# A change to a kernel

A Trainium2 kernel in raw Bass. Each change is traced through the code before it is run; then its result is given, and at the end why.

## The inputs

From the reference program:

~~~python
kernel_name = 'mk_vit_tower_d2_tok_img1024_r4_81aaeb'
~~~

The reference program's inputs, by name, type and shape:

~~~text
x: float32 [128, 3, 64, 64]
L0_tok_W: float32 [256, 768]
L0_tok_b: float32 [256]
L0_tok_pos_emb: float32 [16, 256]
L0_attn_W_uv: float32 [256, 512]
L0_attn_W_o: float32 [256, 256]
L0_attn_rpe_in_w: float32 [1, 32]
L0_attn_rpe_hid_w: float32 [3, 32, 32]
L0_attn_rpe_ln_g: float32 [3, 32]
L0_attn_rpe_ln_b: float32 [3, 32]
L0_attn_rpe_out_w: float32 [32, 256]
L0_attn_decay_gamma: float32 [256]
L0_ffn_U1: float32 [256, 64]
L0_ffn_V1: float32 [64, 1024]
L0_ffn_b1: float32 [1024]
L0_ffn_U2: float32 [1024, 64]
L0_ffn_V2: float32 [64, 256]
L0_ffn_b2: float32 [256]
L1_attn_W_attn: float32 [256, 768]
L1_attn_b_attn: float32 [768]
L1_attn_W_proj: float32 [256, 256]
L1_attn_b_proj: float32 [256]
L1_attn_score_gain: float32 []
L1_ffn_w_gate: float32 [1024, 256]
L1_ffn_w_up: float32 [1024, 256]
L1_ffn_w_down: float32 [256, 1024]
~~~

## The kernel

This version passes the check below. Parts that the changes do not touch are left out, as marked.

~~~python
import math
from contextlib import ExitStack
import concourse.bass as bass
from concourse import mybir
from concourse.alu_op_type import AluOpType as ALU
F32 = mybir.dt.float32
BF16 = mybir.dt.bfloat16
ACT = mybir.ActivationFunctionType
AX = mybir.AxisListType
ADD_OVER_PARTITIONS = bass.bass_isa.ReduceOp.add
P = 128
IMAGES, SEQ = 128, 16
TOKENS = IMAGES * SEQ
HID = 256
CT = HID // P
PDIM = 768
PK = PDIM // P
CHUNK = 256
TT = CHUNK // P
IPT = P // SEQ
NCHUNK = TOKENS // CHUNK
GROUP = 4
PASSES = NCHUNK // GROUP
FEAT, RPE_LAYERS = 32, 3
RANK, DFF = 64, 1024
FF = DFF // P
HALF = 512
HEADS, HD = 16, 16
HPC = P // HD
EPS = 1e-5
ATT_EPS = 1e-6
LOWER = 0.99
QCLIP = 1e-5
ROUND = 1.5 * 2.0 ** 23
SCHEDULE = [(w.rstrip("0123456789").rstrip("."), int(w[-1])) for w in """
    patch.0 patch.1 turn0.0 patch.2 uv.0 turn0.1 patch.3 turn0.2 uv.1 conv.0 turn0.3 uv.2 uv.3
    wo.0 conv.1 turn1.0 wo.1 u1.0 conv.2 turn1.1 ffn.0 u1.1 ffn.1 v2.0 wo.2 conv.3 v2.1 wo.3
    ternary.0
    turn2.0 turn1.2 qk.0 turn2.1 u1.2 turn1.3 vv.0 qk.1 ffn.2 scores.0 u1.3 vv.1 scores.1 sums.0
    ffn.3 spread.0 sums.1 v2.2 av.0 spread.1 v2.3 proj.0 av.1 proj.1
    turn2.2 turn3.0 qk.2 turn2.3 gate.0 vv.2 qk.3 quant.0 scores.2 turn3.1 vv.3 turn4.0 scores.3
    sums.2 gate.1 down.0 quant.1 sums.3 spread.2 turn4.1 spread.3 av.2 down.1 av.3 proj.2 proj.3
    turn3.2 turn3.3 gate.2 quant.2 turn4.2 gate.3 down.2 quant.3 turn4.3 down.3
""".split()]
BANKS = {
# ... lines 46 to 52 left out
class Ring:
    def __init__(self, nc, ctx, name, size):
        self.size = size
        self.bank = [ctx.enter_context(nc.psum_tensor(f"{name}{i}", [P, HALF], F32)) for i in range(size)]
        self.ready = ctx.enter_context(nc.semaphore(f"{name}_ready"))
        self.out = ctx.enter_context(nc.semaphore(f"{name}_out"))
        self.place, self.uses = {}, 0
        for stage, c in SCHEDULE:
            self.place[stage, c] = self.uses
            self.uses += BANKS.get(stage, {}).get(name, 0)
        assert self.uses % size == 0
    def at(self, stage, c, k=0):
        return self.bank[(self.place[stage, c] + k) % self.size]
    def count(self, it, stage, c, k=0):
        return it * self.uses + self.place[stage, c] + k + 2
    def free(self, it, stage, c, k=0):
        return it * self.uses + max(self.place[stage, c] + k - self.size + 1, 0) + 1
def positions(*stages):
    return {s: n for n, s in enumerate(s for s in SCHEDULE if s[0] in stages)}
def per_image(ap):
    return ap.rearrange("p (b s) -> p b s", s=SEQ)
def vit_tower(nc, x, w_patch, pos, b_patch, w_uv, w_o, rpe_in, rpe_hid, rpe_g, rpe_b, rpe_out,
              decay, u1, v1, b1, u2, v2, b2, w_qkv, b_qk, b_v, w_proj, b_proj, gain, w_gate, w_up,
              w_down, ident, image_of, causal, index, out):
    with ExitStack() as ctx:
        def sb(name, shape, dt=F32):
            return ctx.enter_context(nc.sbuf_tensor(name, shape, dt))
        def sem(name):
            return ctx.enter_context(nc.semaphore(name))
        wp_sb = sb("wp_sb", [P, PK, HID])
        posb = sb("posb", [P, HID])
        bpatch_sb = sb("bpatch_sb", [P, HID])
# ... lines 85 to 100 left out
        id_sb = sb("id_sb", [P, P])
        id_bf = sb("id_bf", [P, P], BF16)
        image_sb = sb("image_sb", [P, IPT])
        causal_sb = sb("causal_sb", [P, SEQ])
        half_pow = sb("half_pow", [P, TT])
        round_sb = sb("round_sb", [P, 1])
        eps_sb = sb("eps_sb", [P, TT])
        index_sb = sb("index_sb", [SEQ, 1])
        rin_sb = sb("rin_sb", [SEQ, FEAT])
        rg_sb = sb("rg_sb", [SEQ, RPE_LAYERS, FEAT])
        rb_sb = sb("rb_sb", [SEQ, RPE_LAYERS, FEAT])
        rhid_sb = sb("rhid_sb", [FEAT, RPE_LAYERS, FEAT])
        rout_sb = sb("rout_sb", [FEAT, HID])
        rh = sb("rh", [SEQ, FEAT])
        rz = sb("rz", [SEQ, FEAT])
        rstats = sb("rstats", [SEQ, 6])
        rmv = sb("rmv", [SEQ, 2])
        rve = sb("rve", [SEQ, 1])
        rrstd = sb("rrstd", [SEQ, 1])
        rhT = sb("rhT", [FEAT, SEQ])
        decay_sb = sb("decay_sb", [P, CT])
        gamma = sb("gamma", [P, CT, SEQ])
        gamma_step = sb("gamma_step", [P, CT, 1])
        taps = sb("taps", [P, CT, SEQ])
# ... lines 125 to 142 left out
        qT = [sb(f"qT{i}", [P, CT, CHUNK]) for i in range(2)]
# ... lines 144 to 147 left out
        q_blocks = sb("q_blocks", [P, CT, HPC, CHUNK])
        att_blocks = sb("att_blocks", [P, TT, IPT, HID])
        s_abs = [sb(f"s_abs{i}", [P, TT, HID]) for i in range(2)]
        att = [sb(f"att{i}", [P, TT, HID]) for i in range(2)]
# ... lines 152 to 167 left out
        rows = Ring(nc, ctx, "rows", 2)
        turned = Ring(nc, ctx, "turned", 2)
        wide = Ring(nc, ctx, "wide", 4)
        x_landed = [sem(f"x_landed{i}") for i in range(2)]
        wp_landed = sem("wp_landed")
        small_landed = sem("small_landed")
        mix_landed = sem("mix_landed")
# ... lines 175 to 177 left out
        cleared = sem("cleared")
        blocks_cleared = sem("blocks_cleared")
        tap_vec = sem("tap_vec")
        tap_act = sem("tap_act")
        tap_pe = sem("tap_pe")
        tap_pool = sem("tap_pool")
# ... lines 184 to 186 left out
        tern_done = sem("tern_done")
# ... lines 188 to 192 left out
        conv_out = sem("conv_out")
        q_landed = sem("q_landed")
# ... lines 195 to 200 left out
        att_landed = sem("att_landed")
# ... lines 202 to 204 left out
        vec_chain = sem("vec_chain")
        out_landed = [sem(f"out_landed{i}") for i in range(GROUP)]
        NORM = positions("patch", "wo", "v2", "proj")
        TURN = positions("turn0", "turn1", "turn2", "turn3")
        BIAS = positions("turn1", "turn2")
        ORDER = {s: positions(s) for s in ("conv", "qk", "scores", "spread", "quant", "sums")}
        VEC_CHAIN_PER_PASS = 244
        def nth(it, table, stage, c, step=1):
            return (it * len(table) + table[stage, c] + 1) * step
        MLP_LOADS, QKV_LOADS = 16 * 7, 16 * 6
        def tap_vec_norm(layer, step):
            return 1 + 6 * layer + (2, 5, 6)[step]
        x_ch = x.rearrange("n p k t -> n p (k t)")
# ... lines 218 to 220 left out
        def _(sp):
            def load_x(chunk, c):
                sp.dma_start(xT[c % 2][:, :, :].rearrange("p k t -> p (k t)"),
                             x_ch[bass.ds(chunk, 1), :, :].rearrange("n p f -> p (n f)")).then_inc(x_landed[c % 2], 16)
            for c in range(GROUP):
                sp.sem_inc(out_landed[c], 1)
            sp.dma_start(wp_sb[:, :, :], w_patch).then_inc(wp_landed, 16)
            load_x(0, 0)
            sp.dma_start(posb[:, :], pos).then_inc(wp_landed, 16)
            sp.dma_start(bpatch_sb[:, :], b_patch).then_inc(wp_landed, 16)
            load_x(1, 1)
            sp.dma_start(wuv_sb[:, :, :], w_uv).then_inc(mix_landed, 16)
            sp.dma_start(wo_sb[:, :, :], w_o).then_inc(mix_landed, 16)
            def one_pass(it, last):
                for stage, c in SCHEDULE:
                    if stage == "patch" and c < 2:
                        sp.wait_ge(rows.ready, rows.count(it, "patch", c))
                        load_x(it * GROUP + c + 2, c)
                    elif stage == "patch" and not last:
                        sp.wait_ge(rows.ready, rows.count(it, "patch", c))
                        load_x(it * GROUP + c + 2, c)
                    elif stage == "qk":
                        sp.wait_ge(blocks_cleared, 1)
                        sp.wait_ge(wide.out, wide.count(it, "qk", c, 1))
                        if c:
                            sp.wait_ge(wide.ready, wide.count(it, "scores", c - 1))
                        for g in range(HPC):
                            p = slice(g * HD, (g + 1) * HD)
                            sp.dma_start(q_blocks[p, :, g, :], qT[c % 2][p, :, :]).then_inc(q_landed, 16)
                    elif stage == "spread":
                        sp.wait_ge(blocks_cleared, 2)
                        sp.wait_ge(rows.out, rows.count(it, "spread", c))
                        if c:
                            sp.wait_ge(turned.ready, turned.count(it, "av", c - 1))
                        for b in range(IPT):
                            p = slice(b * SEQ, (b + 1) * SEQ)
                            sp.dma_start(att_blocks[p, :, b, :], att[c % 2][p, :, :]).then_inc(att_landed, 16)
                    elif stage == "down":
                        sp.wait_ge(rows.out, rows.count(it, "down", c))
                        sp.dma_start(out_ch[bass.ds(it * GROUP + c, 1), :, :, :].rearrange("n p t c -> p (n t) c"),
                                     h[c][:, :, :]).then_inc(out_landed[c], 16)
            with sp.Fori(0, PASSES - 1) as it:
                one_pass(it, last=False)
            one_pass(PASSES - 1, last=True)
            for c in range(GROUP):
                sp.wait_ge(out_landed[c], 16 * PASSES + 1)
        @block.gpsimd
        def _(pool):
            pool.memset(half_pow[:, :], -0.5).then_inc(cleared, 1)
            pool.memset(round_sb[:, :], ROUND).then_inc(cleared, 1)
            pool.memset(eps_sb[:, :], EPS).then_inc(cleared, 1)
            for i in range(2):
                pool.wait_ge(cleared, 3 + i)
                pool.memset(low[i][RANK:RANK + 1, :], 1.0).then_inc(cleared, 1)
            for layer in range(RPE_LAYERS):
                pool.wait_ge(cleared, 5)
                pool.wait_ge(tap_vec, tap_vec_norm(layer, 0))
                pool.tensor_tensor(rve[:, :], rmv[:, 1:2], eps_sb[0:SEQ, 0:1], ALU.add).then_inc(tap_pool, 1)
                pool.wait_ge(tap_pool, 2 * layer + 1)
                pool.tensor_tensor(rrstd[:, :], rve[:, :], half_pow[0:SEQ, 0:1], ALU.pow).then_inc(tap_pool, 1)
            for i in range(2):
                for e in range(2):
                    pool.memset(k_par[e][i][:, :, :], 0.0).then_inc(cleared, 1)
                    pool.memset(v_par[e][i][:, :, :], 0.0).then_inc(cleared, 1)
            with pool.Fori(0, PASSES) as it:
                for stage, c in SCHEDULE:
                    if (stage, c) in NORM:
                        pool.wait_ge(var_ready, nth(it, NORM, stage, c))
                        pool.tensor_tensor(ve[c][:, :], mv[c][:, :, 1], eps_sb[:, :], ALU.add).then_inc(var_eps, 1)
                        pool.wait_ge(var_eps, nth(it, NORM, stage, c))
                        pool.tensor_tensor(rstd[c][:, :], ve[c][:, :], half_pow[:, :], ALU.pow).then_inc(rstd_ready, 1)
                    elif stage in ("turn1", "turn2"):
                        pool.wait_ge(z_ready, nth(it, TURN, stage, c))
                        if stage == "turn1":
                            pool.wait_ge(mlp_landed, MLP_LOADS)
                        else:
                            pool.wait_ge(qkv_landed, QKV_LOADS)
                        bias = b2_sb if stage == "turn1" else bproj_sb
                        pool.tensor_tensor(h[c][:, :, :], h[c][:, :, :],
                                           bias[:, None, :].to_broadcast([P, TT, HID]), ALU.add).then_inc(biased, 1)
                    elif stage == "ternary":
                        with pool.If(it < 1):
                            pool.wait_ge(tern_abs, 3)
                            pool.partition_all_reduce(wtot[:, :], wsum[:, :], P, ADD_OVER_PARTITIONS).then_inc(tern_sum, 1)
                            pool.wait_ge(tern_done, 3)
                            pool.memset(q_blocks[:, :, :, :], 0.0).then_inc(blocks_cleared, 1)
                            pool.memset(att_blocks[:, :, :, :], 0.0).then_inc(blocks_cleared, 1)
        @block.scalar
        def _(act):
# ... lines 310 to 322 left out
            for dst, src in ((image_sb[:, :], image_of), (causal_sb[:, :], causal)):
                act.dma_start(dst, src).then_inc(mix_landed, 16)
            for ring in (turned, wide):
                act.sem_inc(ring.out, 1)
            act.wait_ge(small_landed, 16 * 8)
            act.activation(decay_sb[:, :], decay_sb[:, :], ACT.Exp, scale=-1.0).then_inc(tap_act, 1)
            act.wait_ge(tap_vec, 1)
            act.activation(rh[:, :], rh[:, :], ACT.Silu).then_inc(tap_act, 1)
            for layer in range(RPE_LAYERS):
                act.wait_ge(tap_pe, 2 * layer + 2)
                act.activation(rh[:, :], wide.bank[1][0:SEQ, 0:FEAT], ACT.Silu).then_inc(tap_act, 1)
            def wide_out(it, stage, c, k, dst, func, **how):
                act.wait_ge(wide.ready, wide.count(it, stage, c, k))
                act.activation(dst, wide.at(stage, c, k)[:, :], func, **how).then_inc(wide.out, 1)
            def turned_out(it, stage, c, k, dst, src):
                act.wait_ge(turned.ready, turned.count(it, stage, c, k))
                act.activation(dst, src, ACT.Copy).then_inc(turned.out, 1)
            with act.Fori(0, PASSES) as it:
                for stage, c in SCHEDULE:
                    b = c % 2
                    if stage in ("turn0", "turn1", "turn2"):
                        turned_out(it, stage, c, 0, zT[c][:, :, :].rearrange("p a b -> p (a b)"), turned.at(stage, c)[:, :])
                    elif stage == "uv":
                        if c >= 2:
                            act.wait_ge(conv_out, nth(it, ORDER["conv"], "conv", c - 2))
                        wide_out(it, stage, c, 0, v[b][:, :, :].rearrange("p a b -> p (a b)"), ACT.Silu)
                        wide_out(it, stage, c, 1, u[c][:, :, :].rearrange("p a b -> p (a b)"), ACT.Silu)
                    elif stage == "u1":
                        act.wait_ge(cleared, 5)
                        turned_out(it, stage, c, 0, low[b][0:RANK, :], turned.at(stage, c)[0:RANK, 0:CHUNK])
                    elif stage == "ffn":
# ... lines 354 to 372 left out
                    elif stage == "scores":
                        act.wait_ge(wide.ready, wide.count(it, stage, c))
                        s = wide.at(stage, c)[:, :]
                        a = att[b][:, :, :].rearrange("p a b -> p (a b)")
# ... lines 377 to 408 left out
        def _(pe):
            for ring in (rows, turned, wide):
                pe.sem_inc(ring.ready, 1)
            pe.wait_ge(small_landed, 16 * 8)
            for layer in range(RPE_LAYERS):
                pe.wait_ge(tap_vec, tap_vec_norm(layer, 1))
                pe.transpose(wide.bank[0][0:FEAT, 0:SEQ], rz[:, :], id_sb[0:SEQ, 0:SEQ]).then_inc(tap_pe, 1)
                pe.wait_ge(tap_vec, tap_vec_norm(layer, 2))
                pe.matmul(wide.bank[1][0:SEQ, 0:FEAT], rhT[:, :], rhid_sb[:, layer, :], start=True, stop=True).then_inc(tap_pe, 1)
            pe.wait_ge(tap_act, 2 + RPE_LAYERS)
            pe.transpose(wide.bank[0][0:FEAT, 0:SEQ], rh[:, :], id_sb[0:SEQ, 0:SEQ]).then_inc(tap_pe, 1)
            pe.wait_ge(tap_vec, tap_vec_norm(RPE_LAYERS - 1, 2) + 1)
            for ct in range(CT):
                ins = pe.matmul(wide.bank[1][:, ct * SEQ:(ct + 1) * SEQ], rout_sb[:, ct * P:(ct + 1) * P], rhT[:, :],
                                start=True, stop=True)
            ins.then_inc(tap_pe, 1)
            pe.wait_ge(tap_vec, tap_vec_norm(RPE_LAYERS - 1, 2) + 2)
            def row_tiles(it, stage, c, lhsT, rhs, kt):
                pe.wait_ge(rows.out, rows.free(it, stage, c))
                for t in range(TT):
                    for k in range(kt):
                        ins = pe.matmul(rows.at(stage, c)[:, t * HID:(t + 1) * HID], lhsT(k, t), rhs(k),
                                        start=(k == 0), stop=(k == kt - 1))
                ins.then_inc(rows.ready, 1)
            def turn(it, stage, c, k, blocks, identity):
                pe.wait_ge(turned.out, turned.free(it, stage, c, k))
                for dst, src in blocks:
                    ins = pe.transpose(dst, src, identity[:, :])
                ins.then_inc(turned.ready, 1)
            def columns(it, stage, c, k, weights, src, first):
                pe.wait_ge(wide.out, wide.free(it, stage, c, k))
                for n in range(CT):
                    for ct in range(CT):
                        ins = pe.matmul(wide.at(stage, c, k)[:, n * CHUNK:(n + 1) * CHUNK],
                                        weights[:, ct, first + n * P:first + (n + 1) * P], src[:, ct, :],
                                        start=(ct == 0), stop=(ct == CT - 1))
                ins.then_inc(wide.ready, 1)
            def tok(t):
                return slice(t * P, (t + 1) * P)
            with pe.Fori(0, PASSES) as it:
                for stage, c in SCHEDULE:
                    b = c % 2
                    if stage == "patch":
# ... lines 452 to 459 left out
                    elif stage == "uv":
                        pe.wait_ge(mix_landed, 64)
                        pe.wait_ge(turned.out, turned.count(it, "turn0", c))
                        columns(it, stage, c, 0, wuv_sb, zT[c], HID)
                        columns(it, stage, c, 1, wuv_sb, zT[c], 0)
                    elif stage == "wo":
                        pe.wait_ge(conv_out, nth(it, ORDER["conv"], "conv", c))
                        row_tiles(it, stage, c, lambda k, t: o[b][:, k, tok(t)], lambda k: wo_sb[:, k, :], CT)
                    elif stage == "u1":
                        pe.wait_ge(mlp_landed, MLP_LOADS)
                        pe.wait_ge(turned.out, turned.count(it, "turn1", c))
                        for ct in range(CT):
                            ins = pe.matmul(turned.at(stage, c)[0:RANK, 0:CHUNK], u1_sb[:, ct, :], zT[c][:, ct, :],
# ... lines 473 to 476 left out
                        def inner(j):
                            pe.wait_ge(wide.out, wide.free(it, "ffn", c, j))
                            for n in range(2):
                                f = 2 * j + n
                                ins = pe.matmul(wide.at("ffn", c, j)[:, n * CHUNK:(n + 1) * CHUNK], v1_sb[:, f * P:(f + 1) * P],
                                                low[b][:, :], start=True, stop=True)
                            ins.then_inc(wide.ready, 1)
                        def outer(j):
                            pe.wait_ge(wide.out, wide.count(it, "ffn", c, j))
                            for n in range(2):
                                f = 2 * j + n
                                ins = pe.matmul(turned.at("ffn", c)[n * RANK:(n + 1) * RANK, 0:CHUNK], u2_sb[:, f, :], hid[:, f, :],
                                                start=(j == 0), stop=(j == FF // 2 - 1))
                            return ins
# ... lines 491 to 508 left out
                    elif stage == "scores":
                        pe.wait_ge(k_ready, nth(it, ORDER["qk"], "qk", c))
                        pe.wait_ge(q_landed, nth(it, ORDER["qk"], "qk", c, 16 * HPC))
                        pe.wait_ge(wide.out, wide.free(it, stage, c))
# ... lines 513 to 535 left out
                    elif stage == "spread":
                        pe.wait_ge(inv_ready, nth(it, ORDER["sums"], "sums", c))
                        pe.wait_ge(rows.out, rows.free(it, stage, c))
                        for n in range(TT * CT):
                            ins = pe.transpose(rows.at(stage, c)[:, n * P:(n + 1) * P],
                                               s_abs[b][:, n // CT, (n % CT) * P:(n % CT + 1) * P], id_sb[:, :])
                        ins.then_inc(rows.ready, 1)
                    elif stage == "av":
                        pe.wait_ge(att_landed, nth(it, ORDER["spread"], "spread", c, 16 * IPT))
                        pe.wait_ge(rows.out, rows.count(it, "vv", c))
                        pe.wait_ge(turned.out, turned.free(it, stage, c))
                        for t in range(TT):
# ... lines 548 to 585 left out
        def _(vec):
            vec.sem_inc(rows.out, 1)
            vec.wait_ge(small_landed, 16 * 8)
            vec.tensor_scalar(rh[:, :], rin_sb[:, :], index_sb[:, :], None, ALU.mult).then_inc(tap_vec, 1)
            done = 1
            def tap(ins):
                nonlocal done
                done += 1
                ins.then_inc(tap_vec, 1)
            def tap_settled():
                vec.wait_ge(tap_vec, done)
            for layer in range(RPE_LAYERS):
                vec.wait_ge(tap_act, 2 + layer)
                tap(vec.bn_stats(rstats[:, :], rh[:, :]))
                tap_settled()
# ... lines 601 to 609 left out
                assert done == tap_vec_norm(layer, 1)
                vec.wait_ge(tap_pe, 2 * layer + 1)
                tap(vec.tensor_copy(rhT[:, :], wide.bank[0][0:FEAT, 0:SEQ]))
            vec.wait_ge(tap_pe, 2 * RPE_LAYERS + 1)
            tap(vec.tensor_copy(rhT[:, :], wide.bank[0][0:FEAT, 0:SEQ]))
            vec.wait_ge(tap_pe, 2 * RPE_LAYERS + 2)
            tap(vec.tensor_copy(taps[:, :, :], wide.bank[1][:, 0:CT * SEQ].rearrange("p (a b) -> p a b", b=SEQ)))
            tap(vec.tensor_scalar(decay_sb[:, :], decay_sb[:, :], 1.0, None, ALU.add))
            tap_settled()
            tap(vec.reciprocal(decay_sb[:, :], decay_sb[:, :]))
            tap(vec.memset(gamma[:, :, 0:1], 1.0))
            tap_settled()
            tap(vec.tensor_scalar(gamma[:, :, 1], decay_sb[:, :], 1.0 - LOWER, LOWER, ALU.mult, ALU.add))
            tap_settled()
            for n in (2, 4, 8):
                tap(vec.tensor_tensor(gamma_step[:, :, 0], gamma[:, :, n - 1], gamma[:, :, 1], ALU.mult))
                tap_settled()
                tap(vec.tensor_tensor(gamma[:, :, n:2 * n], gamma[:, :, 0:n], gamma_step[:, :, :].to_broadcast([P, CT, n]), ALU.mult))
                tap_settled()
            tap(vec.tensor_tensor(taps[:, :, :], taps[:, :, :], gamma[:, :, :], ALU.mult))
            tap(vec.tensor_copy(id_bf[:, :], id_sb[:, :]))
            vec.wait_ge(wp_landed, 48)
            tap(vec.tensor_tensor(posb[:, :], posb[:, :], bpatch_sb[:, :], ALU.add))
            tap_settled()
            chain = 0
            def link(ins):
                nonlocal chain
                chain += 1
                ins.then_inc(vec_chain, 1)
            def settled(it, behind=0):
                vec.wait_ge(vec_chain, it * VEC_CHAIN_PER_PASS + chain - behind)
            def moments(it, c):
                for t in range(TT):
                    link(vec.bn_stats(stats[c][:, t, :], h[c][:, t, :]))
                settled(it)
                vec.nop(nofuse=True)
                for t in range(TT):
                    ins = vec.bn_aggr(mv[c][:, t, :], stats[c][:, t, :])
                ins.then_inc(var_ready, 1)
            def add_rows(it, stage, c, other):
                vec.wait_ge(rows.ready, rows.count(it, stage, c))
                vec.tensor_tensor(h[c][:, :, :], rows.at(stage, c)[:, :].rearrange("p (a b) -> p a b", a=TT), other,
                                  ALU.add).then_inc(rows.out, 1)
                vec.wait_ge(rows.out, rows.count(it, stage, c))
                if stage != "down":
                    moments(it, c)
            norm_of = {"turn0": "patch", "turn1": "wo", "turn2": "v2", "turn3": "proj"}
            with vec.Fori(0, PASSES) as it:
                for stage, c in SCHEDULE:
                    b = c % 2
                    if stage == "patch":
# ... lines 661 to 668 left out
                    elif stage in norm_of:
# ... lines 670 to 696 left out
                        settled(it)
                        vec.tensor_scalar(xq[b][:, :, :], z[slot][:, :, :], ROUND, None, ALU.subtract).then_inc(z_ready, 1)
                    elif stage == "conv":
                        vec.wait_ge(wide.out, wide.count(it, "uv", c, 0))
                        for lag in range(SEQ):
# ... lines 702 to 710 left out
                        vec.wait_ge(wide.out, wide.count(it, "uv", c, 1))
                        settled(it)
                        vec.tensor_tensor(o[b][:, :, :], o[b][:, :, :], u[c][:, :, :], ALU.mult).then_inc(conv_out, 1)
                    elif stage == "ternary":
                        with vec.If(it < 1):
                            vec.wait_ge(tern_sum, 1)
                            vec.tensor_scalar(wmean[:, :], wtot[:, :], 1.0 / (HID * DFF), QCLIP, ALU.mult, ALU.max).then_inc(tern_vec, 1)
                            vec.wait_ge(tern_vec, 1)
                            vec.reciprocal(winv[:, :], wmean[:, :]).then_inc(tern_vec, 1)
# ... lines 720 to 803 left out
def kernel(x, L0_tok_W, L0_tok_b, L0_tok_pos_emb, L0_attn_W_uv, L0_attn_W_o, L0_attn_rpe_in_w,
# ... lines 805 to 811 left out
    def tiles(w):
        w = np.asarray(w)
        return np.ascontiguousarray(w.reshape(-1, P, w.shape[1]).transpose(1, 0, 2))
    def on_rows(vec, n=P):
        vec = np.asarray(vec)
        return np.ascontiguousarray(np.broadcast_to(vec[None], (n,) + vec.shape))
    def on_channels(vec):
        return np.ascontiguousarray(np.asarray(vec).reshape(-1, P).T)
# ... lines 820 to 825 left out
    data = {
        "x": patches,
        "w_patch": tiles(np.asarray(L0_tok_W).T),
        "pos": np.ascontiguousarray(np.tile(np.asarray(L0_tok_pos_emb), (IPT, 1))),
# ... lines 830 to 838 left out
        "u1": tiles(L0_ffn_U1),
# ... lines 840 to 859 left out
    args = {n: nc.dram_tensor(f"in_{n}", a.shape, mybir.dt.from_np(a.dtype), kind="ExternalInput").ap()
            for n, a in data.items()}
    out = nc.dram_tensor("out", (TOKENS, HID), F32, kind="ExternalOutput").ap()
# ... lines 863 to 866 left out
~~~

## The check

Each version is built for the chip and then run in the instruction-level simulator with its race detector on. The run must end, and the outputs must be finite and agree with the reference within bounds. A version can fail by a data race, a semaphore race, a deadlock, NaN or inf, wrong values, a read of memory that it has not written, or a refusal by the build. The simulator fills memory that was never written with NaN and refuses most reads of bytes that still belong to an earlier tile.

## Change 1, to the kernel above

~~~diff
--- before.py
+++ after.py
@@ -27,19 +27,21 @@
 HALF = 512
 HEADS, HD = 16, 16
 HPC = P // HD
+CONV = ("conva", "convb", "convc", "convd")
+LAGS = SEQ // len(CONV)
 EPS = 1e-5
 ATT_EPS = 1e-6
 LOWER = 0.99
 QCLIP = 1e-5
 ROUND = 1.5 * 2.0 ** 23
-SCHEDULE = [(w.rstrip("0123456789").rstrip("."), int(w[-1])) for w in """
-    patch.0 patch.1 turn0.0 patch.2 uv.0 turn0.1 patch.3 turn0.2 uv.1 conv.0 turn0.3 uv.2 uv.3
-    wo.0 conv.1 turn1.0 wo.1 u1.0 conv.2 turn1.1 ffn.0 u1.1 ffn.1 v2.0 wo.2 conv.3 v2.1 wo.3
+SCHEDULE = [(w[:-2], int(w[-1])) for w in """
+    patch.0 taps.0 patch.1 taps.1 turn0.0 patch.2 taps.2 taps.3 uv.0 turn0.1 patch.3 turn0.2 uv.1 conva.0 convb.0 turn0.3 convc.0 convd.0 uv.2 conva.1 convb.1 uv.3
+    wo.0 convc.1 convd.1 turn1.0 wo.1 u1.0 conva.2 convb.2 turn1.1 convc.2 convd.2 ffn.0 u1.1 ffn.1 v2.0 wo.2 conva.3 convb.3 v2.1 convc.3 convd.3 wo.3
     ternary.0
-    turn2.0 turn1.2 qk.0 turn2.1 u1.2 turn1.3 vv.0 qk.1 ffn.2 scores.0 u1.3 vv.1 scores.1 sums.0
-    ffn.3 spread.0 sums.1 v2.2 av.0 spread.1 v2.3 proj.0 av.1 proj.1
-    turn2.2 turn3.0 qk.2 turn2.3 gate.0 vv.2 qk.3 quant.0 scores.2 turn3.1 vv.3 turn4.0 scores.3
-    sums.2 gate.1 down.0 quant.1 sums.3 spread.2 turn4.1 spread.3 av.2 down.1 av.3 proj.2 proj.3
+    turn2.0 turn1.2 qk.0 qblk.0 turn2.1 u1.2 turn1.3 vv.0 qk.1 ffn.2 scores.0 qblk.1 u1.3 vv.1 scores.1 sums.0
+    ffn.3 spread.0 ablk.0 sums.1 v2.2 av.0 spread.1 ablk.1 v2.3 proj.0 av.1 proj.1
+    turn2.2 turn3.0 qk.2 qblk.2 turn2.3 gate.0 vv.2 qk.3 quant.0 scores.2 qblk.3 turn3.1 vv.3 turn4.0 scores.3
+    sums.2 gate.1 down.0 quant.1 sums.3 spread.2 ablk.2 turn4.1 spread.3 av.2 ablk.3 down.1 av.3 proj.2 proj.3
     turn3.2 turn3.3 gate.2 quant.2 turn4.2 gate.3 down.2 quant.3 turn4.3 down.3
 """.split()]
 BANKS = {
@@ -176,7 +178,6 @@
         qkv_landed = sem("qkv_landed")
         raw_landed = sem("raw_landed")
         cleared = sem("cleared")
-        blocks_cleared = sem("blocks_cleared")
         tap_vec = sem("tap_vec")
         tap_act = sem("tap_act")
         tap_pe = sem("tap_pe")
@@ -191,14 +192,16 @@
         z_ready = sem("z_ready")
         biased = sem("biased")
         conv_out = sem("conv_out")
-        q_landed = sem("q_landed")
+        q_lower = sem("q_lower")
+        q_upper = sem("q_upper")
         k_ready = sem("k_ready")
         squared = sem("squared")
         masked = sem("masked")
         powered = sem("powered")
         sums_abs_read = sem("sums_abs_read")
         inv_ready = sem("inv_ready")
-        att_landed = sem("att_landed")
+        att_lower = sem("att_lower")
+        att_upper = sem("att_upper")
         scale_ready = sem("scale_ready")
         scaled = sem("scaled")
         quantised = sem("quantised")
@@ -207,7 +210,7 @@
         NORM = positions("patch", "wo", "v2", "proj")
         TURN = positions("turn0", "turn1", "turn2", "turn3")
         BIAS = positions("turn1", "turn2")
-        ORDER = {s: positions(s) for s in ("conv", "qk", "scores", "spread", "quant", "sums")}
+        ORDER = {s: positions(s) for s in ("convd", "qk", "scores", "spread", "quant", "sums")}
         VEC_CHAIN_PER_PASS = 244
         def nth(it, table, stage, c, step=1):
             return (it * len(table) + table[stage, c] + 1) * step
@@ -239,22 +242,6 @@
                     elif stage == "patch" and not last:
                         sp.wait_ge(rows.ready, rows.count(it, "patch", c))
                         load_x(it * GROUP + c + 2, c)
-                    elif stage == "qk":
-                        sp.wait_ge(blocks_cleared, 1)
-                        sp.wait_ge(wide.out, wide.count(it, "qk", c, 1))
-                        if c:
-                            sp.wait_ge(wide.ready, wide.count(it, "scores", c - 1))
-                        for g in range(HPC):
-                            p = slice(g * HD, (g + 1) * HD)
-                            sp.dma_start(q_blocks[p, :, g, :], qT[c % 2][p, :, :]).then_inc(q_landed, 16)
-                    elif stage == "spread":
-                        sp.wait_ge(blocks_cleared, 2)
-                        sp.wait_ge(rows.out, rows.count(it, "spread", c))
-                        if c:
-                            sp.wait_ge(turned.ready, turned.count(it, "av", c - 1))
-                        for b in range(IPT):
-                            p = slice(b * SEQ, (b + 1) * SEQ)
-                            sp.dma_start(att_blocks[p, :, b, :], att[c % 2][p, :, :]).then_inc(att_landed, 16)
                     elif stage == "down":
                         sp.wait_ge(rows.out, rows.count(it, "down", c))
                         sp.dma_start(out_ch[bass.ds(it * GROUP + c, 1), :, :, :].rearrange("n p t c -> p (n t) c"),
@@ -272,18 +259,20 @@
             for i in range(2):
                 pool.wait_ge(cleared, 3 + i)
                 pool.memset(low[i][RANK:RANK + 1, :], 1.0).then_inc(cleared, 1)
-            for layer in range(RPE_LAYERS):
-                pool.wait_ge(cleared, 5)
-                pool.wait_ge(tap_vec, tap_vec_norm(layer, 0))
-                pool.tensor_tensor(rve[:, :], rmv[:, 1:2], eps_sb[0:SEQ, 0:1], ALU.add).then_inc(tap_pool, 1)
-                pool.wait_ge(tap_pool, 2 * layer + 1)
-                pool.tensor_tensor(rrstd[:, :], rve[:, :], half_pow[0:SEQ, 0:1], ALU.pow).then_inc(tap_pool, 1)
+            pool.wait_ge(cleared, 5)
             for i in range(2):
                 for e in range(2):
                     pool.memset(k_par[e][i][:, :, :], 0.0).then_inc(cleared, 1)
                     pool.memset(v_par[e][i][:, :, :], 0.0).then_inc(cleared, 1)
             with pool.Fori(0, PASSES) as it:
                 for stage, c in SCHEDULE:
+                    if stage == "taps" and c < RPE_LAYERS:
+                        with pool.If(it < 1):
+                            pool.wait_ge(cleared, 5)
+                            pool.wait_ge(tap_vec, tap_vec_norm(c, 0))
+                            pool.tensor_tensor(rve[:, :], rmv[:, 1:2], eps_sb[0:SEQ, 0:1], ALU.add).then_inc(tap_pool, 1)
+                            pool.wait_ge(tap_pool, 2 * c + 1)
+                            pool.tensor_tensor(rrstd[:, :], rve[:, :], half_pow[0:SEQ, 0:1], ALU.pow).then_inc(tap_pool, 1)
                     if (stage, c) in NORM:
                         pool.wait_ge(var_ready, nth(it, NORM, stage, c))
                         pool.tensor_tensor(ve[c][:, :], mv[c][:, :, 1], eps_sb[:, :], ALU.add).then_inc(var_eps, 1)
@@ -303,8 +292,25 @@
                             pool.wait_ge(tern_abs, 3)
                             pool.partition_all_reduce(wtot[:, :], wsum[:, :], P, ADD_OVER_PARTITIONS).then_inc(tern_sum, 1)
                             pool.wait_ge(tern_done, 3)
-                            pool.memset(q_blocks[:, :, :, :], 0.0).then_inc(blocks_cleared, 1)
-                            pool.memset(att_blocks[:, :, :, :], 0.0).then_inc(blocks_cleared, 1)
+                    elif stage == "qblk":
+                        pool.wait_ge(mix_landed, 64)
+                        pool.wait_ge(wide.out, wide.count(it, "qk", c, 1))
+                        if c:
+                            pool.wait_ge(wide.ready, wide.count(it, "scores", c - 1))
+                        pool.nop(nofuse=True)
+                        for g in range(HPC // 2, HPC):
+                            ins = pool.tensor_scalar(q_blocks[:, :, g, :], qT[c % 2][:, :, :], image_sb[:, g:g + 1], 1.0,
+                                                     ALU.mult, ALU.mult)
+                        ins.then_inc(q_upper, 1)
+                    elif stage == "ablk":
+                        pool.wait_ge(rows.out, rows.count(it, "spread", c))
+                        if c:
+                            pool.wait_ge(turned.ready, turned.count(it, "av", c - 1))
+                        pool.nop(nofuse=True)
+                        for g in range(IPT // 2, IPT):
+                            ins = pool.tensor_scalar(att_blocks[:, :, g, :], att[c % 2][:, :, :], image_sb[:, g:g + 1], 1.0,
+                                                     ALU.mult, ALU.mult)
+                        ins.then_inc(att_upper, 1)
         @block.scalar
         def _(act):
             for dst, src in ((index_sb[:, :], index), (rin_sb[:, :], rpe_in), (id_sb[:, :], ident),
@@ -324,13 +330,6 @@
                 act.dma_start(dst, src).then_inc(mix_landed, 16)
             for ring in (turned, wide):
                 act.sem_inc(ring.out, 1)
-            act.wait_ge(small_landed, 16 * 8)
-            act.activation(decay_sb[:, :], decay_sb[:, :], ACT.Exp, scale=-1.0).then_inc(tap_act, 1)
-            act.wait_ge(tap_vec, 1)
-            act.activation(rh[:, :], rh[:, :], ACT.Silu).then_inc(tap_act, 1)
-            for layer in range(RPE_LAYERS):
-                act.wait_ge(tap_pe, 2 * layer + 2)
-                act.activation(rh[:, :], wide.bank[1][0:SEQ, 0:FEAT], ACT.Silu).then_inc(tap_act, 1)
             def wide_out(it, stage, c, k, dst, func, **how):
                 act.wait_ge(wide.ready, wide.count(it, stage, c, k))
                 act.activation(dst, wide.at(stage, c, k)[:, :], func, **how).then_inc(wide.out, 1)
@@ -340,11 +339,20 @@
             with act.Fori(0, PASSES) as it:
                 for stage, c in SCHEDULE:
                     b = c % 2
+                    if stage == "taps" and c < RPE_LAYERS:
+                        with act.If(it < 1):
+                            if c == 0:
+                                act.wait_ge(small_landed, 16 * 8)
+                                act.activation(decay_sb[:, :], decay_sb[:, :], ACT.Exp, scale=-1.0).then_inc(tap_act, 1)
+                                act.wait_ge(tap_vec, 1)
+                                act.activation(rh[:, :], rh[:, :], ACT.Silu).then_inc(tap_act, 1)
+                            act.wait_ge(tap_pe, 2 * c + 2)
+                            act.activation(rh[:, :], wide.bank[1][0:SEQ, 0:FEAT], ACT.Silu).then_inc(tap_act, 1)
                     if stage in ("turn0", "turn1", "turn2"):
                         turned_out(it, stage, c, 0, zT[c][:, :, :].rearrange("p a b -> p (a b)"), turned.at(stage, c)[:, :])
                     elif stage == "uv":
                         if c >= 2:
-                            act.wait_ge(conv_out, nth(it, ORDER["conv"], "conv", c - 2))
+                            act.wait_ge(conv_out, nth(it, ORDER["convd"], "convd", c - 2))
                         wide_out(it, stage, c, 0, v[b][:, :, :].rearrange("p a b -> p (a b)"), ACT.Silu)
                         wide_out(it, stage, c, 1, u[c][:, :, :].rearrange("p a b -> p (a b)"), ACT.Silu)
                     elif stage == "u1":
@@ -370,6 +378,22 @@
                                 ins = act.activation(dst[:, ct, :], wide.at(stage, c, n)[:, ct * CHUNK:(ct + 1) * CHUNK],
                                                      ACT.Identity, bias=bqk_sb[:, first + ct:first + ct + 1])
                             ins.then_inc(wide.out, 1)
+                    elif stage == "qblk":
+                        act.wait_ge(mix_landed, 64)
+                        act.wait_ge(tern_done, 3)
+                        act.wait_ge(wide.out, wide.count(it, "qk", c, 1))
+                        if c:
+                            act.wait_ge(wide.ready, wide.count(it, "scores", c - 1))
+                        for g in range(HPC // 2):
+                            ins = act.activation(q_blocks[:, :, g, :], qT[b][:, :, :], ACT.Copy, scale=image_sb[:, g:g + 1])
+                        ins.then_inc(q_lower, 1)
+                    elif stage == "ablk":
+                        act.wait_ge(rows.out, rows.count(it, "spread", c))
+                        if c:
+                            act.wait_ge(turned.ready, turned.count(it, "av", c - 1))
+                        for g in range(IPT // 2):
+                            ins = act.activation(att_blocks[:, :, g, :], att[b][:, :, :], ACT.Copy, scale=image_sb[:, g:g + 1])
+                        ins.then_inc(att_lower, 1)
                     elif stage == "scores":
                         act.wait_ge(wide.ready, wide.count(it, stage, c))
                         s = wide.at(stage, c)[:, :]
@@ -409,20 +433,6 @@
         def _(pe):
             for ring in (rows, turned, wide):
                 pe.sem_inc(ring.ready, 1)
-            pe.wait_ge(small_landed, 16 * 8)
-            for layer in range(RPE_LAYERS):
-                pe.wait_ge(tap_vec, tap_vec_norm(layer, 1))
-                pe.transpose(wide.bank[0][0:FEAT, 0:SEQ], rz[:, :], id_sb[0:SEQ, 0:SEQ]).then_inc(tap_pe, 1)
-                pe.wait_ge(tap_vec, tap_vec_norm(layer, 2))
-                pe.matmul(wide.bank[1][0:SEQ, 0:FEAT], rhT[:, :], rhid_sb[:, layer, :], start=True, stop=True).then_inc(tap_pe, 1)
-            pe.wait_ge(tap_act, 2 + RPE_LAYERS)
-            pe.transpose(wide.bank[0][0:FEAT, 0:SEQ], rh[:, :], id_sb[0:SEQ, 0:SEQ]).then_inc(tap_pe, 1)
-            pe.wait_ge(tap_vec, tap_vec_norm(RPE_LAYERS - 1, 2) + 1)
-            for ct in range(CT):
-                ins = pe.matmul(wide.bank[1][:, ct * SEQ:(ct + 1) * SEQ], rout_sb[:, ct * P:(ct + 1) * P], rhT[:, :],
-                                start=True, stop=True)
-            ins.then_inc(tap_pe, 1)
-            pe.wait_ge(tap_vec, tap_vec_norm(RPE_LAYERS - 1, 2) + 2)
             def row_tiles(it, stage, c, lhsT, rhs, kt):
                 pe.wait_ge(rows.out, rows.free(it, stage, c))
                 for t in range(TT):
@@ -448,7 +458,24 @@
             with pe.Fori(0, PASSES) as it:
                 for stage, c in SCHEDULE:
                     b = c % 2
-                    if stage == "patch":
+                    if stage == "taps":
+                        with pe.If(it < 1):
+                            if c < RPE_LAYERS:
+                                pe.wait_ge(small_landed, 16 * 8)
+                                pe.wait_ge(tap_vec, tap_vec_norm(c, 1))
+                                pe.transpose(wide.bank[0][0:FEAT, 0:SEQ], rz[:, :], id_sb[0:SEQ, 0:SEQ]).then_inc(tap_pe, 1)
+                                pe.wait_ge(tap_vec, tap_vec_norm(c, 2))
+                                pe.matmul(wide.bank[1][0:SEQ, 0:FEAT], rhT[:, :], rhid_sb[:, c, :], start=True, stop=True).then_inc(tap_pe, 1)
+                            else:
+                                pe.wait_ge(tap_act, 2 + RPE_LAYERS)
+                                pe.transpose(wide.bank[0][0:FEAT, 0:SEQ], rh[:, :], id_sb[0:SEQ, 0:SEQ]).then_inc(tap_pe, 1)
+                                pe.wait_ge(tap_vec, tap_vec_norm(RPE_LAYERS - 1, 2) + 1)
+                                for ct in range(CT):
+                                    ins = pe.matmul(wide.bank[1][:, ct * SEQ:(ct + 1) * SEQ], rout_sb[:, ct * P:(ct + 1) * P], rhT[:, :],
+                                                    start=True, stop=True)
+                                ins.then_inc(tap_pe, 1)
+                                pe.wait_ge(tap_vec, tap_vec_norm(RPE_LAYERS - 1, 2) + 2)
+                    elif stage == "patch":
                         pe.wait_ge(wp_landed, 48)
                         pe.wait_ge(x_landed[b], it * (16 * GROUP // 2) + 16 * (c // 2 + 1))
                         row_tiles(it, stage, c, lambda k, t: xT[b][:, k, tok(t)], lambda k: wp_sb[:, k, :], PK)
@@ -463,7 +490,7 @@
                         columns(it, stage, c, 0, wuv_sb, zT[c], HID)
                         columns(it, stage, c, 1, wuv_sb, zT[c], 0)
                     elif stage == "wo":
-                        pe.wait_ge(conv_out, nth(it, ORDER["conv"], "conv", c))
+                        pe.wait_ge(conv_out, nth(it, ORDER["convd"], "convd", c))
                         row_tiles(it, stage, c, lambda k, t: o[b][:, k, tok(t)], lambda k: wo_sb[:, k, :], CT)
                     elif stage == "u1":
                         pe.wait_ge(mlp_landed, MLP_LOADS)
@@ -508,7 +535,8 @@
                         row_tiles(it, stage, c, lambda k, t: zT[c][:, k, tok(t)], lambda k: wqkv_sb[:, k, 2 * HID:], CT)
                     elif stage == "scores":
                         pe.wait_ge(k_ready, nth(it, ORDER["qk"], "qk", c))
-                        pe.wait_ge(q_landed, nth(it, ORDER["qk"], "qk", c, 16 * HPC))
+                        pe.wait_ge(q_lower, nth(it, ORDER["qk"], "qk", c))
+                        pe.wait_ge(q_upper, nth(it, ORDER["qk"], "qk", c))
                         pe.wait_ge(wide.out, wide.free(it, stage, c))
                         for t in range(TT):
                             for ct in range(CT):
@@ -541,7 +569,8 @@
                                                s_abs[b][:, n // CT, (n % CT) * P:(n % CT + 1) * P], id_sb[:, :])
                         ins.then_inc(rows.ready, 1)
                     elif stage == "av":
-                        pe.wait_ge(att_landed, nth(it, ORDER["spread"], "spread", c, 16 * IPT))
+                        pe.wait_ge(att_lower, nth(it, ORDER["spread"], "spread", c))
+                        pe.wait_ge(att_upper, nth(it, ORDER["spread"], "spread", c))
                         pe.wait_ge(rows.out, rows.count(it, "vv", c))
                         pe.wait_ge(turned.out, turned.free(it, stage, c))
                         for t in range(TT):
@@ -585,16 +614,17 @@
         @block.vector
         def _(vec):
             vec.sem_inc(rows.out, 1)
-            vec.wait_ge(small_landed, 16 * 8)
-            vec.tensor_scalar(rh[:, :], rin_sb[:, :], index_sb[:, :], None, ALU.mult).then_inc(tap_vec, 1)
-            done = 1
+            done = 0
             def tap(ins):
                 nonlocal done
                 done += 1
                 ins.then_inc(tap_vec, 1)
             def tap_settled():
                 vec.wait_ge(tap_vec, done)
-            for layer in range(RPE_LAYERS):
+            def tap_layer(layer):
+                if layer == 0:
+                    vec.wait_ge(small_landed, 16 * 8)
+                    tap(vec.tensor_scalar(rh[:, :], rin_sb[:, :], index_sb[:, :], None, ALU.mult))
                 vec.wait_ge(tap_act, 2 + layer)
                 tap(vec.bn_stats(rstats[:, :], rh[:, :]))
                 tap_settled()
@@ -610,34 +640,36 @@
                 assert done == tap_vec_norm(layer, 1)
                 vec.wait_ge(tap_pe, 2 * layer + 1)
                 tap(vec.tensor_copy(rhT[:, :], wide.bank[0][0:FEAT, 0:SEQ]))
-            vec.wait_ge(tap_pe, 2 * RPE_LAYERS + 1)
-            tap(vec.tensor_copy(rhT[:, :], wide.bank[0][0:FEAT, 0:SEQ]))
-            vec.wait_ge(tap_pe, 2 * RPE_LAYERS + 2)
-            tap(vec.tensor_copy(taps[:, :, :], wide.bank[1][:, 0:CT * SEQ].rearrange("p (a b) -> p a b", b=SEQ)))
-            tap(vec.tensor_scalar(decay_sb[:, :], decay_sb[:, :], 1.0, None, ALU.add))
-            tap_settled()
-            tap(vec.reciprocal(decay_sb[:, :], decay_sb[:, :]))
-            tap(vec.memset(gamma[:, :, 0:1], 1.0))
-            tap_settled()
-            tap(vec.tensor_scalar(gamma[:, :, 1], decay_sb[:, :], 1.0 - LOWER, LOWER, ALU.mult, ALU.add))
-            tap_settled()
-            for n in (2, 4, 8):
-                tap(vec.tensor_tensor(gamma_step[:, :, 0], gamma[:, :, n - 1], gamma[:, :, 1], ALU.mult))
+            def tap_decay():
+                vec.wait_ge(tap_pe, 2 * RPE_LAYERS + 1)
+                tap(vec.tensor_copy(rhT[:, :], wide.bank[0][0:FEAT, 0:SEQ]))
+                vec.wait_ge(tap_pe, 2 * RPE_LAYERS + 2)
+                tap(vec.tensor_copy(taps[:, :, :], wide.bank[1][:, 0:CT * SEQ].rearrange("p (a b) -> p a b", b=SEQ)))
+                tap(vec.tensor_scalar(decay_sb[:, :], decay_sb[:, :], 1.0, None, ALU.add))
                 tap_settled()
-                tap(vec.tensor_tensor(gamma[:, :, n:2 * n], gamma[:, :, 0:n], gamma_step[:, :, :].to_broadcast([P, CT, n]), ALU.mult))
+                tap(vec.reciprocal(decay_sb[:, :], decay_sb[:, :]))
+                tap(vec.memset(gamma[:, :, 0:1], 1.0))
                 tap_settled()
-            tap(vec.tensor_tensor(taps[:, :, :], taps[:, :, :], gamma[:, :, :], ALU.mult))
-            tap(vec.tensor_copy(id_bf[:, :], id_sb[:, :]))
+                tap(vec.tensor_scalar(gamma[:, :, 1], decay_sb[:, :], 1.0 - LOWER, LOWER, ALU.mult, ALU.add))
+                tap_settled()
+                for n in (2, 4, 8):
+                    tap(vec.tensor_tensor(gamma_step[:, :, 0], gamma[:, :, n - 1], gamma[:, :, 1], ALU.mult))
+                    tap_settled()
+                    tap(vec.tensor_tensor(gamma[:, :, n:2 * n], gamma[:, :, 0:n], gamma_step[:, :, :].to_broadcast([P, CT, n]), ALU.mult))
+                    tap_settled()
+                tap(vec.tensor_tensor(taps[:, :, :], taps[:, :, :], gamma[:, :, :], ALU.mult))
+                tap(vec.tensor_copy(id_bf[:, :], id_sb[:, :]))
+                tap_settled()
             vec.wait_ge(wp_landed, 48)
-            tap(vec.tensor_tensor(posb[:, :], posb[:, :], bpatch_sb[:, :], ALU.add))
-            tap_settled()
+            vec.tensor_tensor(posb[:, :], posb[:, :], bpatch_sb[:, :], ALU.add).then_inc(vec_chain, 1)
+            vec.wait_ge(vec_chain, 1)
             chain = 0
             def link(ins):
                 nonlocal chain
                 chain += 1
                 ins.then_inc(vec_chain, 1)
             def settled(it, behind=0):
-                vec.wait_ge(vec_chain, it * VEC_CHAIN_PER_PASS + chain - behind)
+                vec.wait_ge(vec_chain, it * VEC_CHAIN_PER_PASS + chain - behind + 1)
             def moments(it, c):
                 for t in range(TT):
                     link(vec.bn_stats(stats[c][:, t, :], h[c][:, t, :]))
@@ -657,7 +689,13 @@
             with vec.Fori(0, PASSES) as it:
                 for stage, c in SCHEDULE:
                     b = c % 2
-                    if stage == "patch":
+                    if stage == "taps":
+                        with vec.If(it < 1):
+                            if c < RPE_LAYERS:
+                                tap_layer(c)
+                            else:
+                                tap_decay()
+                    elif stage == "patch":
                         vec.wait_ge(out_landed[c], it * 16 + 1)
                         add_rows(it, stage, c, posb[:, None, :].to_broadcast([P, TT, HID]))
                     elif stage == "wo":
@@ -696,9 +734,11 @@
                             link(vec.tensor_scalar(z[slot][:, t, :], z[slot][:, t, :], q_scale[:, t:t + 1], ROUND, ALU.mult, ALU.add))
                         settled(it)
                         vec.tensor_scalar(xq[b][:, :, :], z[slot][:, :, :], ROUND, None, ALU.subtract).then_inc(z_ready, 1)
-                    elif stage == "conv":
-                        vec.wait_ge(wide.out, wide.count(it, "uv", c, 0))
-                        for lag in range(SEQ):
+                    elif stage in CONV:
+                        part = CONV.index(stage)
+                        if part == 0:
+                            vec.wait_ge(wide.out, wide.count(it, "uv", c, 0))
+                        for lag in range(part * LAGS, (part + 1) * LAGS):
                             for ct in range(CT):
                                 src, dst = per_image(v[b][:, ct, :]), per_image(o[b][:, ct, :])
                                 tap_ = taps[:, ct, lag:lag + 1]
@@ -708,9 +748,10 @@
                                     settled(it, 1)
                                     link(vec.scalar_tensor_tensor(dst[:, :, lag:], src[:, :, 0:SEQ - lag], tap_, dst[:, :, lag:],
                                                                   ALU.mult, ALU.add))
-                        vec.wait_ge(wide.out, wide.count(it, "uv", c, 1))
-                        settled(it)
-                        vec.tensor_tensor(o[b][:, :, :], o[b][:, :, :], u[c][:, :, :], ALU.mult).then_inc(conv_out, 1)
+                        if stage == CONV[-1]:
+                            vec.wait_ge(wide.out, wide.count(it, "uv", c, 1))
+                            settled(it)
+                            vec.tensor_tensor(o[b][:, :, :], o[b][:, :, :], u[c][:, :, :], ALU.mult).then_inc(conv_out, 1)
                     elif stage == "ternary":
                         with vec.If(it < 1):
                             vec.wait_ge(tern_sum, 1)
~~~

### Trace

1. Hunks in order.
 - `CONV`, `LAGS = 16 // 4 = 4`; the `SCHEDULE` parser becomes `w[:-2]`; new stages `taps`, `conva`..`convd`, `qblk`, `ablk`.
 - Semaphores `blocks_cleared`, `q_landed`, `att_landed` go; `q_lower`, `q_upper`, `att_lower`, `att_upper` come. `ORDER` keys on `convd`.
 - SP loses the block DMAs.
 - Pool moves its taps work into the loop, drops two memsets, adds `qblk` and `ablk` for g 4..7.
 - ACT moves its taps work into the loop, and adds `qblk` and `ablk` for g 0..3.
 - PE moves its taps work (`wide.bank[0]`, `[1]`) into the loop and waits on the new semaphores.
 - Vector moves the taps work, puts the `posb` add on `vec_chain`, adds 1 in `settled`, and splits the convolution.

2. Parser and rings. `"turn0.0"[:-2]` is `turn0`, and `"ternary.0"[:-2]` is `ternary`. If `conv` has an entry in `BANKS` (left out), it would matter; the printed conv code takes only `wide.out` counts of `uv` and touches no bank of its own. New names give `BANKS.get(stage, {})` empty, so places are unchanged.

3. Taps counts. `done` starts at 0 and the `rh` multiply makes it 1, as `tap_vec_norm` expects: layer 0 has marks 3, 6, 7; layer 2 ends at 19. In `taps.3` the `rhT` copy gives 20 and the `taps` copy 21, and PE waits 20 and 21. ACT gives `tap_act` 2 in `taps.0` before the layer, then 3, 4, 5. PE's last branch waits 5, then raises `tap_pe` to 7 and 8; vector waits 7 and 8. These agree.

4. Can taps deadlock against patch work? Pool order is patch.0, taps.0, patch.1. Vector finishes `add_rows` and `moments` of patch.0 first, so pool's `var_ready` wait is met before its taps.0. PE patch.0 needs only `wp_landed`, x and a free rows bank. ACT reaches taps.0 at once. Layer 2 follows turn0.0 on every engine, whose inputs come from patch.0. No cycle.

5. Do taps share PSUM with live work? Between taps.0 and taps.3 only patch (`rows`) and turn0 (`turned`) run on PE. `uv.0` is the first user of `wide`; PE has waited 21 by then, past both vector reads. ACT's read of bank 1 precedes PE's next matmul there through `tap_act` 3, 4, 5. Closed.

6. The moved `small_landed` waits. PE's first use of `id_sb` outside taps is turn0.0, after taps.0. Vector and ACT first use small inputs in taps.0. `id_bf` and `taps` are written in `tap_decay`, whose last line is now `tap_settled()`, so later vector signals follow them.

7. `If(it < 1)` runs each once; waits inside are absolute and need no pass term. `cleared` was 5 before the k and v memsets begin, so the repeated `cleared >= 5` in pool is already met, and pool alone increments it.

8. `vec_chain`. The posb add makes it 1; `settled` waits `it*244 + chain - behind + 1`. First pass, chain 2: waits 3. In the second pass the offset is still 1. Any direct wait in the omitted lines cannot be judged. The conv split keeps the number of links. At convc.0, lag 8, ct 0, `settled(it, 1)` must cover lag 7 ct 0. With no link between, that is exactly chain - 1. Ct 1 likewise.

9. Conv buffers. conva.2 writes `o[0]`: vector's wo.0 waited for PE's wo.0, earlier in the schedule. conva.3 on `o[1]` follows wo.1. conva.1 starts before wo.0 but on `o[1]`. `uv.2` overwrites `v[0]` after `conv_out` of convd.0. ACT stalls at uv.3 for convd.1; vector must first do wo.0, needing PE uv.3, whose wide bank free needs only ACT's uv.1 evacuation. Then wo.0 runs, and convd.1 follows. No cycle.

10. Who now zeroes the blocks? Every g writes all 128 partitions of `q_blocks[:, :, g, :]` as `qT` times a mask; g 0..3 and 4..7 cover 8. The products are zero off the blocks if `image_of` is one-hot by p//16; its data line is left out, but its shape and name fit, and `HD == SEQ == 16` makes the head and image masks equal. `qT` and `att` are whole and finite.

11. Ternary scratch. The removed memsets followed `tern_done >= 3`. Pool keeps that wait in ternary; ACT's qblk adds it. ablk follows qblk on both engines. `mix_landed >= 64` is four loads of 16: wuv, wo, image, causal.

12. Write after read on blocks. qblk.1 waits `wide.ready` of scores.0, ablk.1 waits `turned.ready` of av.0. For c = 0 of pass 1, `wide.out` of qk.0 follows PE's qk.0, itself behind scores.3; the Trainium skill's TensorE page says matmuls complete in program order. rows spread.0 does the same for av.3.

13. Sources. ACT's qk.2 rewrites `qT[0]` while pool may read it? ACT passed scores.0, which waited PE, which waited `q_upper` 1. `att[0]` at scores.2 follows av.0, where PE waited `att_upper`; who evacuates av is left out, as are the exact lines between, but the same chain once guarded the DMA reads.

14. Counts. `q_lower`, `q_upper` rise once per qblk: pass 0 1..4, pass 1 5..8, equal to `nth` with 4 positions. att semaphores likewise. Only the last of four instructions signals. The skill's PSUM page calls the ACT and GpSimd queues strict FIFO, and each Q7 core finishes its share in order, so the last completion covers the earlier three.

15. Deadlock at new stages. ablk.3 sits after av.2; PE's av.2 needs only ablk.2. ablk.2 needs spread.2 and av.1, both earlier. Pool's ablk.0 precedes v2.2, and vector's spread.0 also precedes v2.2. qblk.3 follows scores.2, which needs qblk.2; pool does turn2.3 after qblk.2, before anything that waits for qk.3. Closed.

16. Operands. Pool reads and writes SBUF only, with a [P, 1] fp32 scalar and an immediate. ACT takes a [P, 1] scale, which the ScalarE page allows. Shapes [128, 2, 256] match. Pool puts a `nop` behind its waits; ACT has none, but its queue is FIFO, so later activations stay behind the first.

17. Weighing. No fault found. The riskiest new access is pool's read of `qT[c % 2]` and `att[c % 2]` beside ACT's later rewrites, closed by PE's `q_upper` and `att_upper` waits ahead of the ready signals. Residual doubt lies in omitted lines and the mask data. The forecast is a pass.

Verdict before the run: it passes the check (chance of passing: 82 in 100).

### Result

The version passed the check.

## Why change 1 passed

A near version failed with a data race:

~~~text
RaceCondition: Serialization hazard (Pool instruction with Q7 core 0 writing SBUF partitions 64-79 then Pool instruction with Q7 core 4 writing SBUF partitions 64-79): the earlier instruction is Pool instruction #9 and engine Pool is only synchronized with Pool instructions through #8 when the current instruction issues; two Q7 cores both reading, or both writing, the same 16 SBUF partitions at the same time can corrupt data and hang the Pool engine (seen on trn2 hardware). Make the Pool engine wait for the earlier instruction's completion before it issues the current one.
Earlier instruction:
[cut]
~~~

From that version to this one:

~~~diff
--- before.py
+++ after.py
@@ -260,4 +260,5 @@
                 pool.wait_ge(cleared, 3 + i)
                 pool.memset(low[i][RANK:RANK + 1, :], 1.0).then_inc(cleared, 1)
+            pool.wait_ge(cleared, 5)
             for i in range(2):
                 for e in range(2):
@@ -433,6 +434,4 @@
             for ring in (rows, turned, wide):
                 pe.sem_inc(ring.ready, 1)
-            for ring in (rows, turned, wide):
-                pe.sem_inc(ring.ready, 1)
             def row_tiles(it, stage, c, lhsT, rhs, kt):
                 pe.wait_ge(rows.out, rows.free(it, stage, c))
~~~

The easiest place to break is the Pool prologue. `low[i][RANK:RANK + 1, :]` starts at partition 64, so by the message's count its Q7 core 0 writes in partitions 64-79. The memsets of `k_par` that follow likely start at partition 0, so core 4 covers partitions 64-79; their shapes are left out.

The loop waits for 3 and then 4, so nothing in it waits for the memset of `low[1]`, which makes `cleared` 5. In the kernel before the change, `pool.wait_ge(cleared, 5)` in the RPE loop stood between the two groups. The change moves that loop into `Fori`, after the memsets, and keeps the order by a new `pool.wait_ge(cleared, 5)` before them.

The near version lacks exactly that line. Its message has core 0 and then core 4 writing partitions 64-79, with Pool synchronized only through #8 and the earlier instruction being #9, likely the memset of `low[1]`. The rule is the message's: two Q7 cores must not both write the same 16 partitions at once. The GPSIMD page supports it in that consecutive Pool instructions are no barrier between cores.

The near version also raised each `ring.ready` twice. The message does not concern this, and its effect alone is not run.

The trace in hindsight. The forecast was right, but the deciding hazard was never examined. Step 7 came nearest: "`cleared` was 5 before the k and v memsets begin" is true only through the added wait, which neither it nor step 1 names, and it asks nothing about Q7 cores.

Step 15 is false in "PE's av.2 needs only ablk.2": `av` also waits on `rows.out` for `vv` and on `turned.out`.

Steps 2, 5, 8, 9, 10 and 13 lean on left-out lines: `BANKS`, direct waits, the `image_of` data and the evacuation of av. For `att[0]`, the printed wait of ACT's ablk.1 on av.0 comes before scores.2. The pass settles the doubts about mask values and counts in the simulator; a chip run is not run.

To carry over. When a block is moved out of a Pool prologue, check whether its waits also separated memsets with different start partitions, since different Q7 cores may then write the same 16 partitions.
